# A change to a kernel

A Trainium2 kernel in Tile for eight cores. Each change is traced through the code before it is run; then its result is given, and at the end why.

## The inputs

From the reference program:

~~~python
kernel_name = 'mk_sandwich_d2_jaxref_r8_517e64'
~~~

The reference program's inputs, by name, type and shape, before any split over the cores:

~~~text
L0_attn_x: bfloat16 [4, 1024, 128]
L0_attn_Wq: bfloat16 [128, 128]
L0_attn_bq: bfloat16 [128]
L0_attn_Wk: bfloat16 [128, 128]
L0_attn_bk: bfloat16 [128]
L0_attn_Wv: bfloat16 [128, 128]
L0_attn_bv: bfloat16 [128]
L0_attn_Wo: bfloat16 [128, 128]
L0_attn_bo: bfloat16 [128]
L0_ffn_Wg: bfloat16 [16, 128]
L0_ffn_W1: bfloat16 [16, 128, 128]
L0_ffn_W2: bfloat16 [16, 64, 128]
L0_ffn_Ws1: bfloat16 [128, 256]
L0_ffn_Ws2: bfloat16 [128, 128]
L1_attn_norm_w: bfloat16 [128]
L1_attn_skip_w: bfloat16 [256, 128]
L1_attn_in_w: bfloat16 [256, 128]
L1_attn_conv_w: bfloat16 [256, 1, 4]
L1_attn_conv_b: bfloat16 [256]
L1_attn_Wd1: bfloat16 [64, 256]
L1_attn_Wd2_w: bfloat16 [256, 64]
L1_attn_Wd2_b: bfloat16 [256]
L1_attn_WB: bfloat16 [16, 256]
L1_attn_WC: bfloat16 [16, 256]
L1_attn_A_log: bfloat16 [256, 16]
L1_attn_W_D: bfloat16 [256]
L1_attn_out_w: bfloat16 [128, 256]
L1_ffn_gate_w: bfloat16 [8, 128]
L1_ffn_w1: bfloat16 [8, 341, 128]
L1_ffn_w2: bfloat16 [8, 341, 128]
L1_ffn_w3: bfloat16 [8, 128, 341]
~~~

## The kernel

This version passes the check below. Parts that the changes do not touch are left out, as marked.

~~~python
import numpy as np
from concourse import mybir
import concourse.bass as bass
from concourse.libnrt import PhysicalAddress, get_dma_mask_from_physical, logical_to_physical_core_id
dt = mybir.dt
AF = mybir.ActivationFunctionType
OP = mybir.AluOpType
F32, F16, BF, I32 = dt.float32, dt.float16, dt.bfloat16, dt.int32
EPS = 1e-5
HID = 341
HT = (114, 114, 113)
WOWN = 2 * 342 + 384
def input_shard_spec():
    chip = ("core_a", "core_b", "hbm")
    return {
        "L0_attn_x": (("core_a", "core_b"), "hbm", None),
        "L1_attn_skip_w": ("hbm", None),
        "L1_attn_Wd2_w": ("hbm", None),
        "L1_attn_Wd2_b": ("hbm",),
        "L1_attn_A_log": ("hbm", None),
        "L1_attn_W_D": ("hbm",),
        "L1_attn_out_w": (None, "hbm"),
# ... lines 23 to 26 left out
def _constants():
# ... lines 28 to 40 left out
    ]
    cat = lambda xs: np.concatenate([np.asarray(x, dtype=np.float16) for x in xs], axis=1)
    return cat(early), cat(late)
def _phys(arm, r):
    return logical_to_physical_core_id(arm.logical - arm.logical % 8 + r, arm.node_id_4, trn_type="TRN2")
def _engines(mask):
    return [e for e in range(16) if mask >> e & 1]
def _bits(es):
    return sum(1 << e for e in es)
def kernel(tc, ins, outs):
    nc = tc.nc
    V, S, G, T, SY = nc.vector, nc.scalar, nc.gpsimd, nc.tensor, nc.sync
    POOL = mybir.EngineType.Pool
# ... lines 54 to 61 left out
    oth0 = (1 - half) * 128
    def bc(ap, shape):
        return ap.to_broadcast(shape)
    import contextlib
    with contextlib.ExitStack() as es:
        ET = mybir.EngineType
        es.enter_context(tc.manual_schedule(engines={ET.PE, ET.Activation, ET.DVE, ET.Pool}))
        W = es.enter_context(tc.sbuf_pool(name="w", bufs=1))
        st = es.enter_context(tc.sbuf_pool(name="st", bufs=2))
        def wt(shape, d, name):
            return W.tile(shape, d, name=name)
        EXPLN = "natural_log_exp_and_others"
        zero = wt([128, 640], BF, "zero")
        V.memset(zero[:].bitcast(F32), 0.0)
        epsc = wt([128, 3], F32, "epsc")
        V.memset(epsc[:, 0:1], EPS)
        V.memset(epsc[:, 1:2], EPS * EPS)
        V.memset(epsc[:, 2:3], EPS / 4096.0 ** 2)
        ones = wt([1, 128], BF, "ones")
        V.memset(ones[:], 1.0)
        x0 = wt([128, 4, 128], BF, "x0")
        tv = lambda ap: ap.rearrange("p (q t) -> p t q", t=4)
        seq_ = lambda ap: ap.rearrange("p (q t) -> p q t", t=4)
        tmaj = lambda ap: ap.rearrange("p (t q) -> p q t", t=4)
        SY.dma_start(out=x0[:], in_=ins["L0_attn_x"][0].rearrange("(p t) f -> p t f", t=4))
        ke = wt([128, 416], F16, "ke")
        S.dma_start(out=ke[:], in_=early_d[:, :])
# ... lines 89 to 148 left out
        wown = wt([128, WOWN], BF, "wown")
        wall = wt([128, 8, WOWN], BF, "wall")
        s_mine = wt([128, 128], F16, "s_mine")
        s_peer = wt([128, 128], F16, "s_peer")
# ... lines 153 to 156 left out
        ysum = wt([128, 512], F32, "ysum")
        fin = wt([128, 4, 128], BF, "fin")
        gath = wt([128, 2, 8, 256], BF, "gath")
        vexp = wt([128, 4, 4, 4, 32], F16, "vexp")
# ... lines 161 to 169 left out
        cc = es.enter_context(tc.collective(
            replica_groups=[list(range(8))],
            shared_outs=[wall[:], s_peer[:], xfull[:], ysum[:], gath[:]],
            sems=6))
        sem_w, sem_s, sem_x, sem_y, *sem_g = cc.sems
        def pair_send(sem, jobs, both):
            for arm in tc.SwitchCoreId([POOL], n=256):
# ... lines 177 to 181 left out
                for r in ranks:
# ... lines 183 to 187 left out
                    d, s_ = jobs(me, r)
                    tr.append(bass.RemoteDMATransfer(
                        dma_engine_mask=_bits(free), srcs=[s_],
                        dsts=[bass.Dst(d, rid=pa.rid, pnc=pa.pnc, write_sem=sem.sem)],
                        alu_op=bass.HOSTGEN_ALU_COPY))
                cc.remote_dma_fused(tr)
        GRP = ((0, 1), (2, 3))
        shift = wt([128, 4], F32, "shift")
        def stats(src, ts):
            b6 = st.tile([128, 2, 6], F32, name="b6", bufs=4)
            mv = st.tile([128, 2, 2], F32, name="mv", bufs=6)
            for k, t in enumerate(ts):
                V.bn_stats(b6[:, k, :], src(t))
            for k in range(2):
                V.bn_aggr(mv[:, k, :], b6[:, k, :])
            return mv
        def rstd(mv, scale=1.0, col=0):
            lv = st.tile([128, 2], F32, name="lv", bufs=4)
            rr = st.tile([128, 2], F32, name="rr", bufs=8)
            S.activation(lv[:], mv[:, :, 1], AF.Ln, bias=epsc[:, col : col + 1], scale=scale)
            S.activation(rr[:], lv[:], AF.Exp, scale=-0.5)
            return rr
        def neg_mr(e, mv, r):
            o = st.tile([128, 2], F32, name="nm", bufs=8)
            if e is V:
                V.scalar_tensor_tensor(o[:], mv[:, :, 0], -1.0, r[:], OP.mult, OP.mult)
            else:
                G.tensor_tensor(o[:], mv[:, :, 0], r[:], OP.mult)
                G.tensor_scalar(o[:], o[:], -1.0, None, OP.mult)
            return o
        def post(src, x_prev, name, acc, eps_col=0, **kw):
            first = []
            for ts in GRP:
                mv = stats(src, ts)
                first.append((mv, rstd(mv, col=eps_col)))
            xn = W.tile([128, 4, 128], F32, name=name)
            res = []
            for (mv, r), ts in zip(first, GRP):
                for k, t in enumerate(ts):
                    V.scalar_tensor_tensor(xn[:, t, :], src(t), r[:, k : k + 1], x_prev[:, t, :], OP.mult, OP.add)
                mv2 = stats(lambda t: xn[:, t, :], ts)
                res.append((mv2, rstd(mv2, **kw)))
            for (mv, r), ts in zip(first, GRP):
                nm = neg_mr(G, mv, r)
                sl = shift[:, ts[0] : ts[0] + 2]
                if acc == 0:
                    G.tensor_copy(sl, nm[:])
                else:
                    G.tensor_tensor(sl, sl, nm[:], OP.add)
            return xn, res
        def normed(x, res, out_, engines):
            for (mv, r), ts in zip(res, GRP):
                nm = neg_mr(V, mv, r)
                for k, t in enumerate(ts):
                    e = engines[t]
                    if e is S:
                        S.activation(out_[:, t, :], x[:, t, :], AF.Identity, bias=nm[:, k : k + 1], scale=r[:, k : k + 1])
                    else:
                        e.tensor_scalar(out_[:, t, :], x[:, t, :], r[:, k : k + 1], nm[:, k : k + 1], OP.mult, OP.add)
        with tc.psum_pool(name="p1", bufs=1) as P1, tc.sbuf_pool(name="wk1", bufs=2) as wk:
            def trp(d=F16):
                return P1.tile([128, 1024] if d != F32 else [128, 512], d, name="tr", tag="tr", bufs=2)
            def mmp(shape):
                return P1.tile(shape, F32, name="mm", tag="mm", bufs=6)
            def warm(n):
                z = mmp([128, 512])
                for _ in range(n):
                    T.matmul(z[:], lhsT=zero[:, 0:128], rhs=zero[:, 128:640], start=True, stop=True)
            warm(8)
            res = []
            for ts in GRP:
                mv = stats(lambda t: x0[:, t, :], ts)
                res.append((mv, rstd(mv)))
            G.tensor_copy(bqkf[:], bqk[:])
            hmaskf = wt([128, 4], F32, "hmaskf")
            G.tensor_copy(hmaskf[:], hmask)
            xh = wk.tile([128, 4, 128], F16, name="xh")
            normed(x0, res, xh, (V, S, V, V))
            G.tensor_copy(ident32[:], ident)
            wT = wt([128, 4, 128], BF, "wT")
            p = trp(BF)
            for i in (1, 0, 2, 3):
                T.transpose(p[:, i * 128 : (i + 1) * 128], wqkvo[:, i, :], identb[:])
# ... lines 271 to 276 left out
            xT = wk.tile([128, 512], F16, name="xT")
# ... lines 278 to 282 left out
            for c in range(4):
                T.matmul(zv[:, c, :], lhsT=xT[:, c * 128 : (c + 1) * 128], rhs=wT[:, 2, :], start=c == 0, stop=False, skip_group_check=True)
                T.matmul(zv[:, c, :], lhsT=ones[:], rhs=bvo[:, 0, :], start=False, stop=c == 3, skip_group_check=True)
            def feat(i, z):
                ee = wk.tile([128, 512], F32, name="fe")
                rr = wk.tile([128, 512], F32, name="fr")
                S.activation(ee[:], z[:], AF.Exp, bias=bqk[:, i : i + 1])
                if i:
                    V.tensor_scalar(rr[:], z[:], bqkf[:, i : i + 1], 0.0, OP.add, OP.max)
                else:
                    S.activation(rr[:], z[:], AF.Relu, bias=bqk[:, i : i + 1])
                o = wk.tile([128, 512], F16, name="qk%d" % i)
                V.scalar_tensor_tensor(o[:], ee[:], 1.0, rr[:], OP.min, OP.add)
                return o
            kT = feat(1, zk)
            warm(4)
# ... lines 299 to 302 left out
            vt = wk.tile([128, 4, 128], F16, name="vt")
            S.activation(vt[:], zv[:], AF.Copy, scale=1.0 / 16)
            S.activation(wT[:, 3, :], pw[:, 384:512], AF.Copy, scale=16.0)
            qx = wk.tile([128, 4, 512], F16, name="qx")
# ... lines 307 to 311 left out
            kt = wk.tile([128, 4, 128], F16, name="kt")
# ... lines 313 to 316 left out
            ssb = wk.tile([128, 3, 128], F16, name="ssb")
            oT = mmp([128, 512])
            cm4 = bc(cmask.unsqueeze(1), [128, 4, 128])
            KIND = "DPAAPAADPAAPDPAD"
            def scores(n):
                c, g = divmod(n, 4)
                sc = mmp([128, 4, 128])
                T.matmul(sc[:], lhsT=kT[32 * g : 32 * g + 32, c * 128 : (c + 1) * 128],
                         rhs=qx[32 * g : 32 * g + 32, :, c * 128 : (c + 1) * 128], start=True, stop=True)
                sm = wk.tile([128, 4, 128], F16, name="sm", bufs=8)
                if KIND[n] == "D":
                    V.tensor_tensor(sm[:], sc[:], cm4, OP.mult)
                else:
                    sf = wk.tile([128, 4, 128], F16, name="sf", bufs=6)
                    S.activation(sf[:], sc[:], AF.Copy)
                    (G if KIND[n] == "P" else V).tensor_tensor(sm[:], sf[:], cm4, OP.mult)
                return sm
            def values(n, sm):
                c, g = divmod(n, 4)
                for hh in range(4):
                    T.matmul(oT[32 * g : 32 * g + 32, c * 128 : (c + 1) * 128], lhsT=vexp[:, c, g, hh, :],
                             rhs=sm[:, hh, :], start=(c == 0 and hh == 0), stop=False, skip_group_check=True)
            sms = []
            for n in range(4):
                sms.append(scores(n))
            spx = mmp([128, 4, 128])
            for c in (3, 0, 1, 2):
                for cc_ in range(c + 1):
                    T.matmul(spx[:, c, :], lhsT=kt[:, cc_, :], rhs=vt[:, cc_, :], start=(c == 3 and cc_ == 0), stop=cc_ == c, skip_group_check=True)
            wps = trp(F32)
            for n in range(4, 22, 2):
                if n < 16:
                    sms.append(scores(n))
                    sms.append(scores(n + 1))
                else:
                    for _ in range(2):
                        T.matmul(wps[:], lhsT=zero[:, 0:128], rhs=zero[:, 128:640], start=True, stop=True)
                if n == 4:
                    V.tensor_tensor(s_mine[:], spx[:, 3, :], bmask, OP.mult)
                    pair_send(sem_s, lambda me, r: (s_peer[:], s_mine[:]), False)
                if n == 8:
                    V.tensor_tensor(ssb[:], spx[:, 0:3, :], bc(bmask.unsqueeze(1), [128, 3, 128]), OP.mult)
                if n == 18:
                    for c in range(1, 4):
                        T.matmul(oT[:, c * 128 : (c + 1) * 128], lhsT=ssb[:, c - 1, :], rhs=qT[:, c * 128 : (c + 1) * 128],
                                 start=False, stop=False, skip_group_check=True)
                if n >= 6:
                    values(n - 6, sms[n - 6])
                    values(n - 5, sms[n - 5])
            cc.wait_inc(sem_s, 16, acquire=[s_peer[:]])
            spre = wk.tile([128, 128], F16, name="spre")
            V.tensor_scalar(spre[:], s_peer[:], flag[:, 0:1], None, OP.mult)
            T.matmul(oT[:], lhsT=spre[:], rhs=qT[:], start=False, stop=True, skip_group_check=True)
            oTs = wk.tile([128, 512], F16, name="oTs")
            S.activation(oTs[:], oT[:], AF.Copy)
            ao = mmp([128, 4, 128])
            for t in range(4):
                T.matmul(ao[:, t, :], lhsT=ones[:], rhs=bvo[:, 1, :], start=t == 0, stop=False, skip_group_check=True)
            for t in range(4):
                T.matmul(ao[:, t, :], lhsT=tv(oTs[:])[:, t, :], rhs=wT[:, 3, :], start=False, stop=t == 3, skip_group_check=True)
            p = trp(BF)
            T.transpose(p[:, 0:16], wg[:], identb[0:16, 0:16])
# ... lines 379 to 383 left out
            for k in range(2):
                p = P1.tile([128, 1024], BF, name="mm", tag="mm", bufs=6)
                for i in range(3):
                    T.transpose(p[:, i * 114 : i * 114 + HT[i]], wn[0 : HT[i], k, i, :], identb[0 : HT[i], 0 : HT[i]])
                wp.append(p)
            p3 = P1.tile([128, 1024], BF, name="mm", tag="mm", bufs=6)
            for i in range(3):
# ... lines 391 to 394 left out
            G.memset(cT8[:].bitcast(F32), 0.0)
            x1, res = post(lambda t: ao[:, t, :], x0, "x1", 0)
            S.preload_act_table_set("silu_and_others")
            xh = wk.tile([128, 4, 128], F32, name="xh32")
            normed(x1, res, xh, (V, G, V, G))
            def hilo(pp, xT, xlo):
                for g in range(2):
                    ps = pp[g][:, 0:256].rearrange("p (t q) -> p t q", t=2)
                    if g:
                        S.activation(tv(xT[:])[:, 2:4, :], ps, AF.Copy)
                    else:
                        V.tensor_copy(tv(xT[:])[:, 0:2, :], ps)
                    V.tensor_tensor(tv(xlo[:])[:, 2 * g : 2 * g + 2, :], ps, tv(xT[:])[:, 2 * g : 2 * g + 2, :], OP.subtract)
            def logits(lg, xT, xlo, w):
                for t in range(4):
                    T.matmul(lg[:, t, :], lhsT=tv(xT[:])[:, t, :], rhs=w, start=t == 0, stop=False, skip_group_check=True)
                    T.matmul(lg[:, t, :], lhsT=tv(xlo[:])[:, t, :], rhs=w, start=False, stop=t == 3, skip_group_check=True)
            pp = [trp(F32), trp(F32)]
            for t in range(4):
                T.transpose(pp[t // 2][:, t % 2 * 128 : t % 2 * 128 + 128], xh[:, t, :], ident32[:])
            xT = wk.tile([128, 512], F16, name="xT")
            xlo = wk.tile([128, 512], F16, name="xlo")
# ... lines 417 to 419 left out
            csb = wk.tile([128, 4, 512], F16, name="csb", bufs=1)
            def front(j):
                gp, up = mmp([128, 512]), mmp([128, 512])
                if j == 8:
                    lhs = (ws1[:, 128:256], ws1[:, 0:128])
                else:
                    lhs = [w1[:, u, 2 * j : 2 * j + 2, :].rearrange("p a b -> p (a b)") for u in (1, 0)]
                T.matmul(gp[:], lhsT=lhs[0], rhs=xT[:], start=True, stop=True)
                T.matmul(up[:], lhsT=lhs[1], rhs=xT[:], start=True, stop=True)
                sg = wk.tile([128, 512], F16, name="sg", bufs=4)
                S.activation(sg[:], gp[:], AF.Silu)
                h0[j] = wk.tile([128, 512], F16, name="h0", bufs=5)
                return lambda: V.tensor_tensor(h0[j][:], up[:], sg[:], OP.mult)
            def weigh(j):
                hts[j] = wk.tile([128, 512], F16, name="hT", bufs=6)
                if j >= 4:
                    (G if j == 5 else V).tensor_tensor(hts[j][:], h0[j][:], csb[:, j - 4, :], OP.mult)
                    return
                cb_ = mmp([128, 512])
                T.matmul(cb_[:], lhsT=sel16[:, j * 128 : (j + 1) * 128], rhs=cT16[:], start=True, stop=True)
                if j % 2:
                    cs = wk.tile([128, 512], F16, name="cs", bufs=3)
# ... lines 442 to 445 left out
            def down(j):
                hT = h0[8] if j == 8 else hts[j]
                rw = ws2[:] if j == 8 else w2[:, j, :]
                for t in range(4):
                    T.matmul(mo[:, t, :], lhsT=tv(hT[:])[:, t, :], rhs=rw, start=(j == 8 and t == 0),
                             stop=(j == 7 and t == 3), skip_group_check=True)
            m8 = st.tile([128, 4, 8], F32, name="m8")
            d, th, k_, em, e_ = (st.tile([128, 4, 16], F32, name=n) for n in ("rd", "rth", "rk", "rem", "re"))
            den = st.tile([128, 4], F32, name="rden")
            cwt = st.tile([128, 4, 16], F16, name="rcw")
# ... lines 456 to 514 left out
            for i in range(2):
                p = trp()
                for k in range(4):
                    T.transpose(p[:, k * 128 : (k + 1) * 128], inwk[:, i, k, :], ident)
                pin.append(p)
            warm(8)
            S.activation(inT[:, 0].rearrange("p a b -> p (a b)"), pin[0][:, 0:512], AF.Copy)
            nwf = wt([128, 1], F32, "nwf")
            G.tensor_copy(nwf[:], wcol[:, 2:3])
            x2, res = post(lambda t: mo[:, t, :], x1, "x2", 1, scale=1.0 + EPS, col=1)
            p = P1.tile([128, 1024], BF, name="mm", tag="mm", bufs=6)
            T.transpose(p[:, 0:128], skw[:], identb[:])
# ... lines 527 to 534 left out
            xh = wk.tile([128, 4, 128], F16, name="xh")
            normed(x2, res, xh, (V, S, V, G))
            pq = [P1.tile([128, 1024], F16, name="mm", tag="mm", bufs=6) for _ in range(2)]
# ... lines 538 to 541 left out
            S.activation(inT[:, 1].rearrange("p a b -> p (a b)"), pin[1][:, 0:512], AF.Copy)
            pair_send(sem_x, lambda me, r: (xfull[:, 32 + 512 * (me % 2) : 32 + 512 * (me % 2) + 512], xm[:]), True)
            wd2T = wt([64, 128], BF, "wd2T")
            S.activation(wd2T[:], pm[0:64, 384:512], AF.Copy)
            pd = mmp([128, 2, 128])
            for i in range(2):
                T.matmul(pd[:, i, :], lhsT=wd1[:, i, :], rhs=wd2T[:], start=i == 0, stop=i == 1, skip_group_check=True)
            warm(8)
            wrep = wt([128, 2, 2, 8, 16], BF, "wrep")
# ... lines 551 to 554 left out
            S.activation(ael[:], pm[:, 320:336], AF.Exp)
            r3 = [(mv, rstd(mv)) for mv, _ in res]
            wdT = wt([128, 2, 128], F16, "wdT")
            V.tensor_copy(wdT[:], pd[:])
# ... lines 559 to 565 left out
            for (mv, r_), ts in zip(r3, GRP):
                r = st.tile([128, 2], F32, name="r4096", bufs=2)
                G.tensor_scalar(r[:], r_[:], 1.0 / 4096, None, OP.mult)
                nm = neg_mr(G, mv, r)
                for k, t in enumerate(ts):
                    G.tensor_scalar(xh3[:, t, :], x2[:, t, :], r[:, k : k + 1], nm[:, k : k + 1], OP.mult, OP.add)
            wdf = wt([128, 1], F32, "wdf")
            G.tensor_scalar(wdf[:], wcol[:, 1:2], 1.0 / 4096, None, OP.mult)
            wdiag = wt([128, 128], BF, "wdiag")
            G.tensor_scalar(wdiag[:], ident, wdf[:, 0:1], None, OP.mult)
            unflag = wt([128, 1], F32, "unflag")
            G.tensor_scalar(unflag[:], flag[:], -1.0, 1.0, OP.mult, OP.add)
            cc.wait_inc(sem_w, inc, acquire=[wall[:]])
        with tc.psum_pool(name="p2", bufs=1, reuse_waits="tile") as P2, tc.sbuf_pool(name="wk2", bufs=2, reuse_waits="tile") as wk:
            def db():
                return P2.tile([128, 1024], F32, name="db", tag="db", bufs=2)
            def xb_():
                return P2.tile([128, 1024], F32, name="xb", tag="xb", bufs=1)
            def mm2(o, lhs, src, first=True, last=True):
                for h in range(2):
                    T.matmul(o[:, h * 512 : (h + 1) * 512], lhsT=lhs, rhs=src(h), start=first, stop=last, skip_group_check=True)
            def warm(n):
                z = db()
                for _ in range(n):
                    T.matmul(z[:, 0:512], lhsT=zero[:, 0:128], rhs=zero[:, 128:640], start=True, stop=True)
            hs = lambda h: slice(h * 512, (h + 1) * 512)
            xs = wt([128, 2, 1024], F16, "xs")
            oo = [db(), db()]
            for h in range(2):
                for i in range(2):
                    for k in range(4):
                        T.matmul(oo[i][:, hs(h)], lhsT=inT[:, i, k, :], rhs=xfull[:, 29 + k + h * 512 : 29 + k + h * 512 + 512],
                                 start=k == 0, stop=k == 3, skip_group_check=True)
                    S.activation(xs[:, i, hs(h)], oo[i][:, hs(h)], AF.Silu, bias=cb[:, i : i + 1])
            S.preload_act_table_set("softplus")
            xsh = lambda i: (lambda h: xs[:, i, hs(h)])
            delta = wt([128, 1024], F16, "delta")
            dx = wt([128, 1024], F16, "dx")
            o = xb_()
            for h in range(2):
                for i in range(2):
                    T.matmul(o[:, hs(h)], lhsT=wdT[:, i, :], rhs=xs[:, i, hs(h)], start=i == 0, stop=i == 1, skip_group_check=True)
            rep = [wt([128, 1024], F16, "rep%d" % b) for b in range(2)]
            ro = []
            for b in range(2):
                q = P2.tile([128, 1024], F32, name="yps", tag="yps", bufs=1) if b else db()
                for i in range(2):
                    mm2(q, wrep[:, i, b].rearrange("p a b -> p (a b)"), xsh(i), i == 0, i == 1)
                ro.append(q)
            for h in range(2):
                S.activation(delta[:, hs(h)], o[:, hs(h)], AF.Softplus, bias=wcol[:, 0:1])
            S.preload_act_table_set("exp_and_others")
            V.tensor_scalar(rep[0][:], ro[0][:], 1.0 / 64, None, OP.mult)
# ... lines 619 to 622 left out
            def dpsum(j):
                dps[j] = db()
                if j < 4:
                    for _ in range(2):
                        T.matmul(dps[j][:, 0:512], lhsT=zero[:, 0:128], rhs=zero[:, 128:640], start=True, stop=True, skip_group_check=True)
                mm2(dps[j], sel_all[:, j * 128 : (j + 1) * 128], lambda h: delta[:, hs(h)])
            def decay(j):
                ab[j] = wk.tile([128, 1024], F32, name="ab", bufs=6)
                S.activation(ab[j][:], dps[j][:], AF.Exp, scale=aneg[:, j : j + 1])
            def xspread(j):
                xb[j] = wk.tile([128, 1024], F16, name="xbs", bufs=10)
                SY.dma_start(out=xb[j][:], in_=dx[8 * j : 8 * j + 8, :].unsqueeze(1).to_broadcast([8, 16, 1024]))
            for j in range(1, 11):
                xspread(j)
            def inject(e, j):
                bb[j] = wk.tile([128, 1024], F16, name="bb", bufs=5)
                e.tensor_tensor(bb[j][:], xb[j][:], rep[0][:], OP.mult)
            def project(e, j):
                pr[j] = wk.tile([128, 1024], F16, name="pr", bufs=6)
                e.tensor_tensor(pr[j][:], hh[j][:], rep[1][:], OP.mult)
            def reduce(j):
                mm2(yps, rbig[:, 120 - 8 * j : 248 - 8 * j], lambda h: pr[j][:, hs(h)], False, False)
            o, q = db(), xb_()
            ab[0] = wk.tile([128, 1024], F32, name="ab", bufs=6)
            bb[0] = wk.tile([128, 1024], F16, name="bb", bufs=5)
            hh[0] = wk.tile([128, 1024], F16, name="hh", bufs=5)
            for h in range(2):
                T.matmul(o[:, hs(h)], lhsT=sel_all[:, 0:128], rhs=delta[:, hs(h)], start=True, stop=True, skip_group_check=True)
                T.matmul(q[:, hs(h)], lhsT=sel_all[:, 0:128], rhs=dx[:, hs(h)], start=True, stop=True, skip_group_check=True)
                S.activation(ab[0][:, hs(h)], o[:, hs(h)], AF.Exp, scale=aneg[:, 0:1])
                V.tensor_tensor(bb[0][:, hs(h)], q[:, hs(h)], rep[0][:, hs(h)], OP.mult)
                V.tensor_tensor_scan(hh[0][:, hs(h)], ab[0][:, hs(h)], bb[0][:, hs(h)], hh[0][:, 511:512] if h else 0.0, OP.mult, OP.add)
            inject(G, 1)
            dpsum(1)
            decay(1)
            S.activation(rep[1][:], ro[1][:], AF.Copy, scale=1.0 / 64)
            yps = P2.tile([128, 1024], F32, name="yps", tag="yps", bufs=1)
# ... lines 660 to 664 left out
            hh[1] = wk.tile([128, 1024], F16, name="hh", bufs=5)
            V.tensor_tensor_scan(hh[1][:], ab[1][:], bb[1][:], 0.0, OP.mult, OP.add)
            for j in range(16):
                if j + 5 < 16:
# ... lines 669 to 672 left out
                if j > 1:
                    hh[j] = wk.tile([128, 1024], F16, name="hh", bufs=5)
                    if j < 15:
                        V.tensor_tensor_scan(hh[j][:], ab[j][:], bb[j][:], 0.0, OP.mult, OP.add)
                    else:
                        for h in range(2):
                            V.tensor_tensor_scan(hh[j][:, hs(h)], ab[j][:, hs(h)], bb[j][:, hs(h)], hh[j][:, 511:512] if h else 0.0, OP.mult, OP.add)
                            if h == 0:
                                pr[14] = wk.tile([128, 1024], F16, name="pr", bufs=6)
                                V.tensor_tensor(pr[14][:, 512:1024], hh[14][:, 512:1024], rep[1][:, 512:1024], OP.mult)
                        G.tensor_tensor(pr[14][:, 0:512], hh[14][:, 0:512], rep[1][:, 0:512], OP.mult)
                if 2 <= j < 14 and j % 2 == 0:
                    inject(V, j + 2)
                if j in (4, 8, 12):
                    project(V, j - 1)
                if 2 <= j <= 10 and j % 2 == 0:
                    inject(G, j + 5)
                if j % 4 != 3 and j != 14:
                    project(G, j)
                if j == 0:
                    inject(G, 5)
                if j == 13:
                    o = db()
                    mm2(o, skT[:], lambda h: xfull[:, 32 + h * 512 : 32 + (h + 1) * 512])
                    gate = wt([128, 1024], F16, "gate")
                    S.preload_act_table_set("silu_and_others")
                    S.activation(gate[:], o[:], AF.Silu)
                    S.preload_act_table_set(EXPLN)
                if j == 3:
                    mm2(yps, wdiag[:], lambda h: xs[:, 0, hs(h)], True, False)
                if j >= 4:
                    reduce(j - 4)
                if j == 15:
                    reduce(12)
                    reduce(13)
                if j >= 13:
                    warm(3 if j < 15 else 1)
            reduce(14)
            pr15 = wk.tile([128, 1024], F16, name="pr", bufs=6)
            yg2 = wk.tile([128, 1024], F16, name="yg2")
            for h in range(2):
                V.tensor_tensor(pr15[:, hs(h)], hh[15][:, hs(h)], rep[1][:, hs(h)], OP.mult)
                T.matmul(yps[:, hs(h)], lhsT=rbig[:, 0:128], rhs=pr15[:, hs(h)], start=False, stop=True, skip_group_check=True)
            for h in range(2):
                V.tensor_tensor(yg2[:, hs(h)], yps[:, hs(h)], gate[:, hs(h)], OP.mult)
                o = P2.tile([128, 4, 128], F32, name="db", tag="db", bufs=2)
                for t in range(4):
                    T.matmul(o[:, t, :], lhsT=tv(yg2[:, hs(h)])[:, t, :], rhs=outT[:], start=t == 0, stop=t == 3, skip_group_check=True)
                S.activation(ypart[:, 4 * h : 4 * h + 4 - h, :], o[:, 0 : 4 - h, :], AF.Copy)
                if h:
                    V.tensor_copy(ypart[:, 7, :], o[:, 3, :])
            yflat = ypart[:].rearrange("p a b -> p (a b)")
            pair_send(sem_y, lambda me, r: (ysum[:], yflat[:, 512 * (r % 2) : 512 * (r % 2) + 512]), False)
            V.scalar_tensor_tensor(zq_[:], ypart[:, 0:4, :], unflag[:, 0:1], xh3[:], OP.mult, OP.add)
            V.scalar_tensor_tensor(zq_[:], ypart[:, 4:8, :], flag[:, 0:1], zq_[:], OP.mult, OP.add)
            cc.wait_inc(sem_y, 16, acquire=[ysum[:]])
        with tc.psum_pool(name="p3", bufs=1, reuse_waits="tile") as P3, tc.sbuf_pool(name="wk3", bufs=2, reuse_waits="tile") as wk:
            def mm3(shape, d=F32):
                return P3.tile(shape, d, name="m3", tag="m3", bufs=7)
            def warm(n):
                z = mm3([128, 512])
                for _ in range(n):
                    T.matmul(z[:], lhsT=zero[:, 0:128], rhs=zero[:, 128:640], start=True, stop=True)
            warm(30)
            zz = wt([128, 4, 128], F32, "zz")
            ys = ysum[:].rearrange("p (t f) -> p t f", t=4)
            for sl in (slice(0, 2), slice(2, 4)):
                V.tensor_tensor(zz[:, sl, :], zq_[:, sl, :], ys[:, sl, :], OP.add)
            x3, res = post(lambda t: zz[:, t, :], x2, "x3", 2, 2)
            S.preload_act_table_set("silu_and_others")
            x4 = wt([128, 4, 128], F32, "x4")
            normed(x3, res, x4, (V, G, V, G))
            pp = [mm3([128, 512]), mm3([128, 512])]
            for t in range(4):
                T.transpose(pp[t // 2][:, t % 2 * 128 : t % 2 * 128 + 128], x4[:, t, :], ident32[:])
            xT = wk.tile([128, 512], F16, name="xT")
            xlo = wk.tile([128, 512], F16, name="xlo")
            warm(3)
            hilo(pp, xT, xlo)
            fo = P3.tile([128, 4, 128], F32, name="fo", tag="fo", bufs=1)
            items = [divmod(n, 3) + (None,) for n in range(18)]
            for u in range(2):
                items += [divmod(n, 3) + (u,) for n in range(18, 24)]
            NI = len(items)
            def wide(n):
                return 512 if items[n][2] is None else 256
            def toks(ap, u):
                return ap[:] if u is None else tv(ap[:])[:, 2 * u : 2 * u + 2, :]
            def proj(n, col, src):
                e, i, u = items[n]
                h = mm3([128, 512])
                o = h[0 : HT[i], 0 : wide(n)]
                if u is not None:
                    o = o.rearrange("p (t q) -> p t q", t=2)
                T.matmul(o, lhsT=wall[:, e, col + i * 114 : col + i * 114 + HT[i]], rhs=toks(src, u), start=True, stop=True)
                return h
            def gatep(n):
                return proj(n, 0, xT)
            xrs = {}
            rsb = wt([128, 6, 512], F16, "rsb")
            def route(e):
                if e > 1:
                    xr = wk.tile([128, 512], F16, name="xr", bufs=3)
                    (G if e % 2 else V).tensor_tensor(xr[:], rsb[:, e - 2, :], xT[:], OP.mult)
                    xrs[e] = xr
                    return
                rb = mm3([128, 512])
                T.matmul(rb[:], lhsT=sel8[:, e * 128 : (e + 1) * 128], rhs=cT8[:], start=True, stop=True)
                xr = wk.tile([128, 512], F16, name="xr", bufs=3)
                S.activation(xr[:], rb[:], AF.Copy)
                xrs[e] = xr
            def upp(n):
                e = items[n][0]
                return proj(n, 342, xrs[e] if e > 1 else xT)
            def fdown(n, ac):
                e, i, u = items[n]
                m = HT[i]
                for k in range(4 if u is None else 2):
                    t = k if u is None else 2 * u + k
                    lhs = tv(ac[0:m, :])[:, t, :] if u is None else ac[0:m, k * 128 : (k + 1) * 128]
                    T.matmul(fo[:, t, :], lhsT=lhs, rhs=wall[0:m, e, 684 + i * 128 : 684 + (i + 1) * 128],
                             start=(n == 0 and t == 0), stop=(n == NI - 1 and t == 3), skip_group_check=True)
            sgs = {}
            def silu(n):
                m, w = HT[items[n][1]], wide(n)
                sgs[n] = wk.tile([128, 512], F16, name="sg", bufs=4)
                S.activation(sgs[n][0:m, 0:w], h1s.pop(n)[0:m, 0:w], AF.Silu)
            h1s, h2s = {0: gatep(0)}, {}
            lg = mm3([128, 4, 8])
            h2s[0] = upp(0)
            logits(lg, xT, xlo, gwT)
            silu(0)
            for n in (1, 2):
                h1s[n] = gatep(n)
                h2s[n] = upp(n)
            m8 = st.tile([128, 4, 8], F32, name="m8")
            for t in range(4):
                V.max(m8[:, t, :], lg[:, t, :])
            d_ = st.tile([128, 4], F32, name="d_")
            th = st.tile([128, 4], F32, name="th")
            w2_ = st.tile([128, 4], F32, name="w2_")
            k1_ = st.tile([128, 4, 8], F32, name="k1_")
            k2_ = st.tile([128, 4, 8], F32, name="k2_")
            cwt = st.tile([128, 4, 8], F16, name="rcw8")
            V.tensor_tensor(d_[:], m8[:, :, 0], m8[:, :, 1], OP.subtract)
            V.tensor_tensor(k1_[:], lg[:], bc(m8[:, :, 0:1], [128, 4, 8]), OP.is_ge)
            V.tensor_tensor(k2_[:], lg[:], bc(m8[:, :, 1:2], [128, 4, 8]), OP.is_ge)
            S.activation(th[:], d_[:], AF.Tanh, scale=0.5)
            silu(1)
            V.tensor_scalar(w2_[:], th[:], -0.5, 0.5, OP.mult, OP.add)
            V.tensor_tensor(k1_[:], k1_[:], bc(th[:].unsqueeze(2), [128, 4, 8]), OP.mult)
            V.tensor_tensor(k2_[:], k2_[:], bc(w2_[:].unsqueeze(2), [128, 4, 8]), OP.mult)
            V.tensor_tensor(cwt[:], k1_[:], k2_[:], OP.add)
            p = mm3([128, 1024], F16)
            for t in range(4):
                T.transpose(p[0:8, t * 128 : (t + 1) * 128], cwt[:, t, :], ident)
            S.activation(seq_(cT8[0:8, :]), tmaj(p[0:8, 0:512]), AF.Copy)
            silu(2)
            for q in range(6):
                SY.dma_start(out=rsb[:, q, :], in_=cT8[q + 2 : q + 3, :].unsqueeze(1).to_broadcast([1, 128, 512]))
            h1s[3] = gatep(3)
            LAG = 4
            acs = {}
            for n in range(NI + LAG):
                if n < NI:
                    e, i, u = items[n]
                    m, w = HT[i], wide(n)
                    if n not in sgs:
                        silu(n)
                    h2 = h2s.pop(n) if n in h2s else upp(n)
                    ac = wk.tile([128, 512], F16, name="hT", bufs=LAG + 2)
                    V.tensor_tensor(ac[0:m, 0:w], h2[0:m, 0:w], sgs.pop(n)[0:m, 0:w], OP.mult)
                    if n < 2:
                        route(n)
                    if e < 2:
                        a2 = wk.tile([128, 512], F16, name="hT2", bufs=LAG + 2)
                        (V if e else G).tensor_tensor(a2[0:m, :], ac[0:m, :], xrs[e][0:m, :], OP.mult)
                        ac = a2
                    acs[n] = ac
                    if n and n + 3 < NI:
                        h1s[n + 3] = gatep(n + 3)
                    if i == 0 and e and e + 1 not in xrs and e < 7:
                        route(e + 1)
                if n >= LAG:
                    fdown(n - LAG, acs.pop(n - LAG))
            S.preload_act_table_set(EXPLN)
            yv = wt([128, 4, 128], F32, "yv")
            incs = []
            last = []
            for ts in GRP:
                mv = stats(lambda t: fo[:, t, :], ts)
                last.append((mv, rstd(mv)))
            for u, ((mv, r), ts) in enumerate(zip(last, GRP)):
                nm = neg_mr(V, mv, r)
                for k, t in enumerate(ts):
                    V.scalar_tensor_tensor(yv[:, t, :], fo[:, t, :], r[:, k : k + 1], x3[:, t, :], OP.mult, OP.add)
                nm2 = st.tile([128, 2], F32, name="nm2")
                V.tensor_tensor(nm2[:], nm[:], shift[:, ts[0] : ts[0] + 2], OP.add)
                for k, t in enumerate(ts):
                    if k:
                        S.activation(fin[:, t, :], yv[:, t, :], AF.Identity, bias=nm2[:, k : k + 1])
                    else:
                        V.tensor_scalar(fin[:, t, :], yv[:, t, :], nm2[:, k : k + 1], None, OP.add)
                incs.append(cc.remote_dma_broadcast_einops(
                    gath[:, u], fin[:, 2 * u : 2 * u + 2, :].rearrange("p a b -> p (a b)"), remote_sem=sem_g[u], repeat="R p f -> S p R f"))
            orow = outs[0].rearrange("b n f -> (b n) f").rearrange("(r p u v) f -> p u r (v f)", r=8, p=128, u=2)
            for u in range(2):
                cc.wait_inc(sem_g[u], incs[u], acquire=[gath[:, u]])
                for k in range(2):
                    (S if k else SY).dma_start(out=orow[:, u, 4 * k : 4 * k + 4, :], in_=gath[:, u, 4 * k : 4 * k + 4, :])
~~~

## The check

Each version is built for the chip and then run in the instruction-level simulator with its race detector on. The run must end, and the outputs must be finite and agree with the reference within bounds. A version can fail by a data race, a semaphore race, a deadlock, NaN or inf, wrong values, a read of memory that it has not written, or a refusal by the build. The simulator fills memory that was never written with NaN and refuses most reads of bytes that still belong to an earlier tile. Tile gives a tile its slot at its first write; tiles of one tag take their slots in the order in which the code first writes them, while other ready work may be reordered; a deadlock over slots is found when the kernel is built. The race detector takes semaphore waits and drains, with what follows from them, as order. Queue order serves between TensorE's matmuls and transposes, except in the row-tile case below; on another engine it does not order a compute instruction's write after an earlier compute instruction's read, whatever the distance. It also counts as data races, when nothing orders them, two engines on one PSUM bank and 32-partition quadrant, reads included; two matmuls from different row tiles of one tiling mode into one bank and quadrant; and two Pool instructions in which different Q7 cores both read or both write the same 16 partitions, the cores being counted from each operand's start partition. A wait on an engine's compute instruction covers its earlier compute instructions. Most reads of SBUF or PSUM bytes last written under another tensor's name are refused, padding included.

## Change 1, to the kernel above

~~~diff
--- before.py
+++ after.py
@@ -237,13 +237,13 @@
             return xn, res
         def normed(x, res, out_, engines):
             for (mv, r), ts in zip(res, GRP):
-                nm = neg_mr(V, mv, r)
+                nm = neg_mr(V, mv, r) if S in [engines[t] for t in ts] else None
                 for k, t in enumerate(ts):
                     e = engines[t]
                     if e is S:
                         S.activation(out_[:, t, :], x[:, t, :], AF.Identity, bias=nm[:, k : k + 1], scale=r[:, k : k + 1])
                     else:
-                        e.tensor_scalar(out_[:, t, :], x[:, t, :], r[:, k : k + 1], nm[:, k : k + 1], OP.mult, OP.add)
+                        e.tensor_scalar(out_[:, t, :], x[:, t, :], mv[:, k, 0:1], r[:, k : k + 1], OP.subtract, OP.mult)
         with tc.psum_pool(name="p1", bufs=1) as P1, tc.sbuf_pool(name="wk1", bufs=2) as wk:
             def trp(d=F16):
                 return P1.tile([128, 1024] if d != F32 else [128, 512], d, name="tr", tag="tr", bufs=2)
@@ -728,7 +728,7 @@
             cc.wait_inc(sem_y, 16, acquire=[ysum[:]])
         with tc.psum_pool(name="p3", bufs=1, reuse_waits="tile") as P3, tc.sbuf_pool(name="wk3", bufs=2, reuse_waits="tile") as wk:
             def mm3(shape, d=F32):
-                return P3.tile(shape, d, name="m3", tag="m3", bufs=7)
+                return P3.tile(shape, d, name="m3", tag="m3", bufs=6)
             def warm(n):
                 z = mm3([128, 512])
                 for _ in range(n):
@@ -749,10 +749,10 @@
             xlo = wk.tile([128, 512], F16, name="xlo")
             warm(3)
             hilo(pp, xT, xlo)
-            fo = P3.tile([128, 4, 128], F32, name="fo", tag="fo", bufs=1)
-            items = [divmod(n, 3) + (None,) for n in range(18)]
+            fo = [P3.tile([128, 2, 128], F32, name="fo", tag="fo", bufs=2) for _ in range(2)]
+            items = [divmod(n, 3) + (None,) for n in range(12)]
             for u in range(2):
-                items += [divmod(n, 3) + (u,) for n in range(18, 24)]
+                items += [divmod(n, 3) + (u,) for n in range(12, 24)]
             NI = len(items)
             def wide(n):
                 return 512 if items[n][2] is None else 256
@@ -772,13 +772,13 @@
             rsb = wt([128, 6, 512], F16, "rsb")
             def route(e):
                 if e > 1:
-                    xr = wk.tile([128, 512], F16, name="xr", bufs=3)
+                    xr = wk.tile([128, 512], F16, name="xr", bufs=6)
                     (G if e % 2 else V).tensor_tensor(xr[:], rsb[:, e - 2, :], xT[:], OP.mult)
                     xrs[e] = xr
                     return
                 rb = mm3([128, 512])
                 T.matmul(rb[:], lhsT=sel8[:, e * 128 : (e + 1) * 128], rhs=cT8[:], start=True, stop=True)
-                xr = wk.tile([128, 512], F16, name="xr", bufs=3)
+                xr = wk.tile([128, 512], F16, name="xr", bufs=6)
                 S.activation(xr[:], rb[:], AF.Copy)
                 xrs[e] = xr
             def upp(n):
@@ -790,8 +790,8 @@
                 for k in range(4 if u is None else 2):
                     t = k if u is None else 2 * u + k
                     lhs = tv(ac[0:m, :])[:, t, :] if u is None else ac[0:m, k * 128 : (k + 1) * 128]
-                    T.matmul(fo[:, t, :], lhsT=lhs, rhs=wall[0:m, e, 684 + i * 128 : 684 + (i + 1) * 128],
-                             start=(n == 0 and t == 0), stop=(n == NI - 1 and t == 3), skip_group_check=True)
+                    T.matmul(fo[t // 2][:, t % 2, :], lhsT=lhs, rhs=wall[0:m, e, 684 + i * 128 : 684 + (i + 1) * 128],
+                             start=(n == 0 and t % 2 == 0), stop=(e == 7 and i == 2 and t % 2 == 1), skip_group_check=True)
             sgs = {}
             def silu(n):
                 m, w = HT[items[n][1]], wide(n)
@@ -830,6 +830,20 @@
             silu(2)
             for q in range(6):
                 SY.dma_start(out=rsb[:, q, :], in_=cT8[q + 2 : q + 3, :].unsqueeze(1).to_broadcast([1, 128, 512]))
+            x3s = wt([128, 4, 128], F32, "x3s")
+            cen = wt([128, 4, 128], F32, "cen")
+            def newton(mv):
+                y, t_, u_, nm = (st.tile([128, 2], F32, name="nw%d" % i, bufs=1) for i in range(4))
+                G.tensor_scalar(nm[:], mv[:, :, 0], -1.0, None, OP.mult)
+                G.tensor_scalar(u_[:], mv[:, :, 1], EPS, None, OP.add)
+                G.tensor_scalar(y[:].bitcast(I32), u_[:].bitcast(I32), -0.5, 1597463007.0, OP.mult, OP.add)
+                G.tensor_scalar(u_[:], u_[:], -0.5, None, OP.mult)
+                for _ in range(3):
+                    G.tensor_tensor(t_[:], y[:], y[:], OP.mult)
+                    G.tensor_tensor(t_[:], t_[:], u_[:], OP.mult)
+                    G.tensor_scalar(t_[:], t_[:], 1.5, None, OP.add)
+                    G.tensor_tensor(y[:], y[:], t_[:], OP.mult)
+                return y, nm
             h1s[3] = gatep(3)
             LAG = 4
             acs = {}
@@ -853,26 +867,30 @@
                         h1s[n + 3] = gatep(n + 3)
                     if i == 0 and e and e + 1 not in xrs and e < 7:
                         route(e + 1)
+                    if n == 8:
+                        for t in range(4):
+                            G.tensor_scalar(x3s[:, t, :], x3[:, t, :], shift[:, t : t + 1], None, OP.add)
+                    if n == 29:
+                        mv0 = stats(lambda t: fo[0][:, t, :], (0, 1))
+                        r0 = newton(mv0)
+                    if n == 32:
+                        for k in range(2):
+                            S.activation(cen[:, k, :], fo[0][:, k, :], AF.Identity, bias=r0[1][:, k : k + 1])
                 if n >= LAG:
                     fdown(n - LAG, acs.pop(n - LAG))
             S.preload_act_table_set(EXPLN)
-            yv = wt([128, 4, 128], F32, "yv")
             incs = []
-            last = []
-            for ts in GRP:
-                mv = stats(lambda t: fo[:, t, :], ts)
-                last.append((mv, rstd(mv)))
-            for u, ((mv, r), ts) in enumerate(zip(last, GRP)):
-                nm = neg_mr(V, mv, r)
-                for k, t in enumerate(ts):
-                    V.scalar_tensor_tensor(yv[:, t, :], fo[:, t, :], r[:, k : k + 1], x3[:, t, :], OP.mult, OP.add)
-                nm2 = st.tile([128, 2], F32, name="nm2")
-                V.tensor_tensor(nm2[:], nm[:], shift[:, ts[0] : ts[0] + 2], OP.add)
-                for k, t in enumerate(ts):
-                    if k:
-                        S.activation(fin[:, t, :], yv[:, t, :], AF.Identity, bias=nm2[:, k : k + 1])
-                    else:
-                        V.tensor_scalar(fin[:, t, :], yv[:, t, :], nm2[:, k : k + 1], None, OP.add)
+            for u in range(2):
+                if u:
+                    mv = stats(lambda t: fo[1][:, t, :], (0, 1))
+                    r = rstd(mv)
+                    for k in range(2):
+                        V.tensor_scalar(cen[:, 2 + k, :], fo[1][:, k, :], mv[:, k, 0:1], None, OP.subtract)
+                else:
+                    r = r0[0]
+                for k in range(2):
+                    t = 2 * u + k
+                    V.scalar_tensor_tensor(fin[:, t, :], cen[:, t, :], r[:, k : k + 1], x3s[:, t, :], OP.mult, OP.add)
                 incs.append(cc.remote_dma_broadcast_einops(
                     gath[:, u], fin[:, 2 * u : 2 * u + 2, :].rearrange("p a b -> p (a b)"), remote_sem=sem_g[u], repeat="R p f -> S p R f"))
             orow = outs[0].rearrange("b n f -> (b n) f").rearrange("(r p u v) f -> p u r (v f)", r=8, p=128, u=2)
~~~

### Trace

**1. Inventory, in diff order.**
- `normed`: `nm` is built only where a group uses S; other engines compute (x − mv mean)·r, so `mv` is read later and by G.
- `mm3`: tag `m3` goes from 7 to 6 slots.
- `fo`: two [128,2,128] F32 tiles, tag `fo`, 2 slots. `items`: 12 full-width items, then experts 4..7 twice in halves.
- `xr`: 6 slots in both branches of `route`.
- `fdown`: indices `fo[t // 2][:, t % 2, :]`, new start and stop.
- New `x3s`, `cen`, `newton` with tiles nw0..nw3 on G.
- Trips 8, 29 and 32 gain G, V and S work.
- Tail: `yv` and `nm2` go; `fin` comes from `cen`, `r`, `x3s`.

**2. `normed` values and operands.** The old form is x·r + (−mean·r); the new one is (x − mean)·r, the same value. `mv[:, k, 0:1]` and `r[:, k : k + 1]` are [128,1] fp32, so two pointer scalars share a dtype. With (V, S, V, V) group 0 contains S and gets `nm`; group 1 has `nm = None` and never indexes it. With (V, G, V, G) neither group touches `nm`. G took pointer scalars here before; only the first op changes. Closed by `if e is S:`.

**3. Does the longer life of `mv` starve its 6 slots?** In order: x0 takes 1, 2; x1 takes 3..6; x2 takes 7..10; x3 takes 11..14; trip 29 takes 15; the tail 16. Even in strict rotation 7 and 8 need x0's pair, read last by the first `normed`; 11 and 12 need x1's result pair, read last by V and G in `normed(x1, ...)`; 15 needs tile 9, read last around `r3` in phase one. Each last read stands earlier in the code and needs nothing from the later tile. No cycle.

**4. PSUM total in p3.** A bank is 2 KiB per partition. Six `m3` slots plus two `fo` tiles (1 KiB each, padded to a bank) make 8 banks, exactly the capacity. `p` as [128,1024] F16 is 2 KiB, one bank. It fits.

**5. Do six `m3` slots deadlock?** First writes on PE: z, pp0, pp1, z, g0, u0, lg, g1, u1, g2, u2, p, g3, rb0, rb1, g4, g5, u3 and so on. At u2 the live tiles are u0, lg, g1, u1, g2, u2: six, with g0 released by `silu(0)`, which needs only g0. At p, `lg` has been released by the two `is_ge` ops and g1 by `silu(1)`; both precede `cwt`. In strict rotation p would take u0's slot, waiting for `ac` of trip 0 on V; that op reads u0 and sg0 and does not need p, so V reaches it. g3 then has lg's slot or another.

Middle trip, n = 13: `silu(13)` frees g13; live are g14, g15, u13, then g16. Four. In the last trips gate tiles stop at n + 3 < 36. No cycle.

**6. `items` and `xr`.** NI = 12 + 12 + 12 = 36. Item 0 = (0,0,None), 11 = (3,2,None), 12 = (4,0,0), 23 = (7,2,0), 24 = (4,0,1), 35 = (7,2,1). Routes: experts 0 and 1 at trips 0 and 1, then 2, 3, 4, 5, 6, 7 at trips 3, 6, 9, 12, 15, 18. `upp(12)` uses `xrs[4]`, made at trip 9; `upp(21)` uses `xrs[7]`, made at 18. At trip 24, `e + 1 not in xrs` is false, so nothing is made twice. Experts 4..7 must survive to trip 35: allocations 7 and 8 (experts 6, 7) reuse experts 0 and 1, last read by `a2` at trips 2 and 5. Four live tiles remain intact. With the former three slots this would have been impossible; six suffices.

**7. Accumulation in `fo`.** At n = 0, `u` is None, so t = 0..3. t = 0 starts bank fo[0], t = 1 meets cleared bits and overwrites its own columns, t = 2 starts fo[1], t = 3 overwrites. The Trainium skill, on PSUM, states that `first_mm` clears the whole bank over the written quadrants; each bank gets exactly one start, before everything else. Stop falls at item 23, t = 1 and item 35, t = 3. Half items use `k * 128` in `ac`, matching the t-major 256 columns from `toks`. Every chunk i of every expert reaches every t exactly once.

**8. Is fo[0] complete at trip 29?** `fdown(23)` is issued in trip 27; trips 28 and 29 issue items 24 and 25, u = 1, which address only fo[1]. Thus `stats` reads a bank with no further writer. The RAW wait is on the last PE write. V reads fo[0] while PE writes fo[1]: different banks. S reads fo[0] at trip 32; could it overlap V's read? Its bias is `r0[1]`, from `nm`, from `mv0`, from `bn_aggr`, after both `bn_stats`. That chain orders the two engines.

**9. `newton` arithmetic.** u = var + EPS; the seed is 1597463007 − 0.5·bits. The int32 operands become fp32, rounding by about 64 units against a 2^23 mantissa, trivial for a seed. Is the immediate −0.5 kept for an integer dtype? The skill's GPSIMD page says the ordinary elementwise path computes in fp32, the exact case it names being a `TENSOR_TENSOR` add with both inputs and the output all one 32-bit integer dtype. Then u becomes −0.5u and y ← y(1.5 − 0.5u·y²) three times, ample. The old `rstd(mv)` used col 0, the same EPS. Residual: the build's acceptance of a float immediate on I32 views is not printed.

**10. Orders inside `newton`.** `u_` is overwritten by −0.5·u after the seed read it on Pool, and queue order does not count. Both are accesses to one Tile tile, and a bitcast names the same tensor; Tile tracks WAR as well as RAW, and nothing here is inside a critical section. `t_` is rewritten only after reading y, which the previous multiply produced. All operands start at partition 0, so each Q7 core meets its own partitions. nw0..nw3 are allocated once.

**11. Trip 8 and the tail.** `x3s` = x3 + shift; `post(..., "x3", 2, 2)` adds its third shift on G before that. Result: (fo − mean)·r + x3 + shift, equal to the old fo·r + x3 + (−mean·r + shift). `cen[:, 0:2]` is written by S at trip 32, `cen[:, 2:4]` by V in the tail, all before `fin` reads them. Both broadcasts still read `fin` after its writes. `Identity` is filler in every set, so the Silu set serves it.

**12. Removed waits and space.** The tail loses S writes into `fin`; V now writes all of it, and Tile rederives the send's wait. The W pool nets +2 KiB (two tiles in, `yv` out); `xr` adds 3 KiB in wk3, opened after wk2, whose tiles are far larger. The full sum cannot be formed with lines left out.

**13. Weighing.** No fault was followed to failure. The riskiest new access is the integer seed on G, closed by the fp32 elementwise path; next is the early read of fo[0], closed by `fdown(23)` in trip 27 and the two-bank split. Forecast: the version is expected to pass.

Verdict before the run: it passes the check (chance of passing: 79 in 100).

### Result

The version passed the check.

## Why change 1 passed

A near version deadlocked:

~~~text
concourse.bass_interp.DeadlockException: Deadlock detected!
Tile xr_2518 (needed by I-2519, InstTensorTensor from kernel.py::776) is waiting for a slot of tag 'xr' (without tag= or offset=, a tile's tag is its name) of pool 'wk3' (bufs=3); all of that tag's slots are held by xr_2408, xr_2446, xr_2484.
If the tiles on a line above must be live at the same time, raise bufs= for their tag or give some of them another tag.
Core 0, ins I-2545, InstMatmult from kernel.py::767 deadlocked waiting for instruction I-2519, InstTensorTensor from kernel.py::776 to complete in instruction I-2545
[cut]
~~~

From that version to this one:

~~~diff
--- before.py
+++ after.py
@@ -773,5 +773,5 @@
             def route(e):
                 if e > 1:
-                    xr = wk.tile([128, 512], F16, name="xr", bufs=3)
+                    xr = wk.tile([128, 512], F16, name="xr", bufs=6)
                     (G if e % 2 else V).tensor_tensor(xr[:], rsb[:, e - 2, :], xT[:], OP.mult)
                     xrs[e] = xr
@@ -779,5 +779,5 @@
                 rb = mm3([128, 512])
                 T.matmul(rb[:], lhsT=sel8[:, e * 128 : (e + 1) * 128], rhs=cT8[:], start=True, stop=True)
-                xr = wk.tile([128, 512], F16, name="xr", bufs=3)
+                xr = wk.tile([128, 512], F16, name="xr", bufs=6)
                 S.activation(xr[:], rb[:], AF.Copy)
                 xrs[e] = xr
~~~

The place where this could most easily break is the life of `xr`. With 12 full-width items, `items += [divmod(n, 3) + (u,) for n in range(12, 24)]` runs experts 4 to 7 twice. Each expert's tile is therefore read by `upp` in the u=0 pass (items 12 to 23) and again in the u=1 pass (items 24 to 35). `route` makes them at trips 9, 12, 15 and 18, so four are live together.

With three slots, expert 7's tile can only replace expert 4's. The near version's message says that `xr_2518` waits while `xr_2408`, `xr_2446` and `xr_2484` hold every slot of `xr`: likely expert 7 against experts 4, 5 and 6. The waiting matmul I-2545 is likely `upp(21)`. Expert 4's slot frees only after `upp(24)` to `upp(26)`, which stand behind `upp(21)` on PE, an engine listed in `manual_schedule`. That closes the cycle.

`bufs=6` on both allocations lets experts 6 and 7 take the slots of experts 0 and 1 (counted in rotation), last read at trips 2 and 5. Before the change, only experts 6 and 7 ran in halves, so three slots sufficed. The rule comes from the message and the code: tiles of one tag live together may not exceed its slots.

On a chip. No chip run of this version is shown, and a pass in the simulator leaves that open.

The trace in hindsight. The forecast was right. Step 6 decides it: it counts experts 4 to 7 live until trip 35 and says that with the former three slots "this would have been impossible", which the near version's deadlock confirms. Its end point is too late for three of them: experts 4, 5 and 6 are last read by `upp(26)`, `upp(29)` and `upp(32)`, and only expert 7 by `upp(35)`. The count of four live together, from trip 18 on, stands.

False: step 2, "only the first op changes". The pair goes from `OP.mult, OP.add` to `OP.subtract, OP.mult`, so both ops change; the values still agree.

Step 9 rested in part on a guess that the build accepts float immediates on I32 views; the pass settles this for the build and the simulator only. The space question that step 12 left open is settled too: the version built. Step 13 ranks the integer seed as riskiest, although the near version broke at the slots of step 6.

To carry over. When a change makes a loop visit the same items a second time, count how many tiles of each tag must stay live until that second visit. Compare that count with `bufs`, given that the in-order engine reaches the second reads only after the later allocations have been used.
